# A change to a kernel

A Trainium2 kernel in Tile. Each change is traced through the code before it is run; then its result is given, and at the end why.

## The inputs

From the reference program:

~~~python
kernel_name = 'mk_adj_preln_d4_adj_256_188fe4'
~~~

The reference program's inputs, by name, type and shape:

~~~text
x: float32 [4096, 256]
adj: float32 [4096, 4096]
L0_gnn_W1: float32 [64, 256]
L0_gnn_W2: float32 [64, 64]
L0_gnn_W3: float32 [64, 256]
L0_gnn_U1: float32 [2, 256, 256]
L0_gnn_U2: float32 [2, 256, 256]
L0_gnn_ln_g: float32 [256]
L0_gnn_ln_b: float32 [256]
L1_gnn_W: float32 [256, 256]
L1_gnn_b: float32 [256]
L2_gnn_W: float32 [256, 256]
L2_gnn_a_l: float32 [4, 64]
L2_gnn_a_r: float32 [4, 64]
L3_gnn_weights: float32 [256, 256]
~~~

## The kernel

This version passes the check below. Parts that the changes do not touch are left out, as marked.

~~~python
from contextlib import ExitStack
from itertools import chain, islice
import concourse.bass as bass
import concourse.tile as tile
from concourse import mybir
from concourse._compat import with_exitstack
from concourse.masks import make_identity
F32 = mybir.dt.float32
BF16 = mybir.dt.bfloat16
I32 = mybir.dt.int32
U32 = mybir.dt.uint32
U8 = mybir.dt.uint8
# ... lines 13 to 15 left out
AX = mybir.AxisListType
# ... lines 17 to 19 left out
P = 128
N = 4096
D = 256
NB = N // P
DC = D // P
DA = 64
HEADS = 4
# ... lines 27 to 31 left out
MANTISSA = 23
# ... lines 33 to 37 left out
QUARTERS = 4
# ... lines 39 to 61 left out
):
    nc = tc.nc
    const = ctx.enter_context(tc.tile_pool(name="const", bufs=1))
# ... lines 65 to 88 left out
    def norm_stats(pool, src, n, mean, scale):
        nc.vector.tensor_reduce(mean, src, AX.X, ALU.add)
# ... lines 91 to 104 left out
    def transposed(pool, psum, src, tag, bufs=None):
# ... lines 106 to 111 left out
    CA = 8
    def load_adj(pool, ib):
        parts = []
        for c in range(0, NB, CA):
            t = pool.tile([P, CA, P], F32, name="adj", tag="adj")
            nc.sync.dma_start(t, adjt[ib, :, c : c + CA, :])
            parts.append(t)
        return parts
    def adj_product(acc, parts, v, own=None):
        for c in range(NB):
            nc.tensor.matmul(
                acc,
                parts[c // CA][:, c % CA, :],
# ... lines 125 to 130 left out
    def layer0_step(n, vf, va):
        with ExitStack() as st:
            kt_pool = st.enter_context(tc.tile_pool(name=f"kt{n}", bufs=1))
            e_pool = st.enter_context(tc.tile_pool(name=f"e{n}", bufs=2))
            adj_pool = st.enter_context(tc.tile_pool(name=f"adj{n}", bufs=3))
            sm = st.enter_context(tc.tile_pool(name=f"sm{n}", bufs=4))
            wk = st.enter_context(tc.tile_pool(name=f"wk{n}", bufs=2))
            one = st.enter_context(tc.tile_pool(name=f"one{n}", bufs=1))
            ps = st.enter_context(tc.tile_pool(name=f"ps{n}", bufs=2, space=PSUM))
# ... lines 140 to 147 left out
            def front(b, e):
# ... lines 149 to 158 left out
                for j in range(N // 512):
                    cols = slice(j * 512, (j + 1) * 512)
# ... lines 161 to 164 left out
                nc.vector.tensor_reduce(neg_max, e, AX.X, ALU.max, negate=True)
# ... lines 166 to 168 left out
            def diffuse(b):
                width = vf.shape[2]
                acc = ps1.tile([P, width], F32, name="pr")
                adj_product(acc, load_adj(adj_pool, b), vf, own=vf[:, b, :])
# ... lines 173 to 178 left out
            def last_kept(es, zs):
                rows = range(len(es))
                thr, t, s, w, u, steps = [], [], [], [], [], []
                for r in rows:
                    thr.append(sm.tile([P, 1], F32, name="thr"))
                    t.append(sm.tile([P, 1], F32, name="t"))
                    s.append(sm.tile([P, 1], F32, name="s"))
                    w.append(sm.tile([P, 1], F32, name="w"))
                    u.append(sm.tile([P, 1], F32, name="u"))
                    steps.append(sm.tile([P, MANTISSA], F32, name="steps"))
# ... lines 189 to 255 left out
            def close(b, xf, xa):
# ... lines 257 to 261 left out
                for i, (vt, u) in enumerate(parts):
# ... lines 263 to 306 left out
    l0 = layer0.enter_context(tc.tile_pool(name="l0", bufs=1))
# ... lines 308 to 311 left out
    wu = [[weights(l0, u[n], f"wu{i}{n}") for n in range(2)] for i, u in enumerate((u1t, u2t))]
    g_all, b_all = across(l0, ln_g, "g_all"), across(l0, ln_b, "b_all")
    with tc.tile_pool(name="h0", bufs=1) as hp:
        h0 = hp.tile([P, NB, D + 1], F32, name="h0")
        nc.vector.memset(h0[:, :, D : D + 1], 1.0)
        with tc.tile_pool(name="x0", bufs=1) as xp, tc.tile_pool(name="x0s", bufs=4) as xs:
            x0 = xp.tile([P, NB, D], F32, name="x0")
            for q in range(4):
                bs = slice(q * NB // 4, (q + 1) * NB // 4)
# ... lines 321 to 325 left out
    with tc.tile_pool(name="v1", bufs=1) as vp:
        xf1 = vp.tile([P, NB, D], F32, name="xf1")
        xa1 = vp.tile([P, NB, D], F32, name="xa1")
        for q in range(4):
            bs = slice(q * NB // 4, (q + 1) * NB // 4)
# ... lines 331 to 336 left out
    for q in range(4):
        bs = slice(q * NB // 4, (q + 1) * NB // 4)
# ... lines 339 to 351 left out
    def convolution(name, w_d, own, finish, bias_d=None):
        with ExitStack() as st:
            vp = st.enter_context(tc.tile_pool(name=f"{name}v", bufs=1))
            adj_pool = st.enter_context(tc.tile_pool(name=f"{name}adj", bufs=12))
            sm = st.enter_context(tc.tile_pool(name=f"{name}sm", bufs=4))
            wk = st.enter_context(tc.tile_pool(name=f"{name}wk", bufs=3))
            ps = st.enter_context(tc.tile_pool(name=f"{name}ps", bufs=2, space=PSUM))
# ... lines 359 to 362 left out
            for b in range(NB):
                acc = ps.tile([P, D], F32, name="acc")
                adj_product(acc, load_adj(adj_pool, b), v, own=v[:, b, :] if own else None)
# ... lines 366 to 377 left out
    with ExitStack() as st:
        vp = st.enter_context(tc.tile_pool(name="gatv", bufs=1))
        sm = st.enter_context(tc.tile_pool(name="gatsm", bufs=4))
        wk = st.enter_context(tc.tile_pool(name="gatwk", bufs=2))
        adj_pool = st.enter_context(tc.tile_pool(name="gatadj", bufs=2))
        mask_pool = st.enter_context(tc.tile_pool(name="gatmask", bufs=10))
        one = st.enter_context(tc.tile_pool(name="gatone", bufs=1))
        ps = st.enter_context(tc.tile_pool(name="gatps", bufs=2, space=PSUM))
# ... lines 386 to 392 left out
        def put(b, pv):
            nc.scalar.copy(wh[:, b, :, :DK], pv.rearrange("p (h d) -> p h d", h=HEADS))
            for score, a in ((sl, al_all), (sr, ar_all)):
                prod = wk.tile([P, HEADS, DK], F32, name="prod")
                nc.vector.tensor_mul(prod.rearrange("p h d -> p (h d)"), pv, a)
                nc.vector.tensor_reduce(score[:, b, :], prod, AX.X, ALU.add)
# ... lines 399 to 403 left out
        for rg in range(N // R):
            b0 = rg * RB
            masks = []
            for g in range(NB // CG):
                at = adj_pool.tile([P, RB, CG, P], F32, name="at")
# ... lines 409 to 424 left out
                masks.append(m)
# ... lines 426 to 437 left out
            for r in range(RB):
# ... lines 439 to 441 left out
                nc.vector.tensor_reduce(top[:, r, :], pm, AX.X, ALU.max)
# ... lines 443 to 451 left out
            for name, src in (("steep_all", steep), ("flat_all", flat)):
# ... lines 453 to 462 left out
                rows.append(t)
# ... lines 464 to 508 left out
    convolution("last", last_w, False, finish3)
# ... lines 510 to 530 left out
):
    nc = tc.nc
    const = ctx.enter_context(tc.tile_pool(name="const", bufs=1))
# ... lines 534 to 558 left out
    for n in range(2):
        names = ("goal", "t", "hi", "room", "extra")
        ends.append({k: const.tile([P, NB], F32, name=f"end_{k}{n}") for k in names})
# ... lines 562 to 577 left out
    CA = NB // QUARTERS
    def load_adj(pool, ib):
        parts = []
        for c in range(0, NB, CA):
            t = pool.tile([P, CA, P], F32, name="adj", tag="adj")
            nc.sync.dma_start(t, adjt[ib, :, c : c + CA, :])
            parts.append(t)
        return parts
    def listed_columns(marks, room, ps):
        flat = marks.rearrange("p l q b -> p (l q b)")
        for q in range(QUARTERS):
            own = q * (NB + CA)
            nc.vector.memset(flat[:, own : own + (P + 1) * (CA - 1) + 1 : P + 1], 0.0)
        keys, ramp = room[:, : CA * P], room[:, CA * P : 2 * CA * P]
        nc.gpsimd.iota(
            ramp.rearrange("p (l i) -> p l i", i=P),
            pattern=[[P, CA], [1, P]],
# ... lines 595 to 598 left out
        for half in range(2):
            cols = slice(half * 4 * P, (half + 1) * 4 * P)
# ... lines 601 to 604 left out
            nc.vector.scalar_tensor_tensor(
                keys[:, cols],
# ... lines 607 to 613 left out
        used = 2 * CA * P
        def some(shape, dtype=F32):
            nonlocal used
            width = 1
            for k in shape:
                width *= k
            t = room[:, used : used + width]
            used += width
            if len(shape) > 1:
                t = t.rearrange("p (k b) -> p k b", b=shape[-1])
            return t.bitcast(dtype)
        lists = some([CAP])
        for k in range(0, CAP, 8):
            nc.vector.max(lists[:, k : k + 8], keys)
            nc.vector.match_replace(keys, lists[:, k : k + 8], keys, 0.0)
            yield
        nc.vector.tensor_reduce(fits, keys, AX.X, ALU.max)
        nc.vector.tensor_scalar(fits, fits, 0.0, None, op0=ALU.is_equal)
        at = some([CHUNKS, NB])
# ... lines 633 to 635 left out
        first = some([1])
        for q in range(QUARTERS):
            nc.vector.memset(first[q * 32 : (q + 1) * 32], q * float(N // QUARTERS))
        none = some([CHUNKS, NB])
        nc.vector.tensor_scalar(none, at, 0.0, 2.0 * N, op0=ALU.is_equal, op1=ALU.mult)
        nc.vector.tensor_scalar(at, at, -1.0, 0.0, op0=ALU.add, op1=ALU.max)
        nc.vector.tensor_scalar(at, at, first, None, op0=ALU.add)
        place = some([CHUNKS, NB], U32)
# ... lines 644 to 647 left out
        chunk_i = some([CHUNKS, NB], U32)
        nc.vector.tensor_scalar(chunk_i, place, 7, None, op0=ALU.logical_shift_right)
        chunk = some([CHUNKS, NB])
# ... lines 651 to 653 left out
        base = some([CHUNKS, NB])
# ... lines 655 to 681 left out
    l0 = layer0.enter_context(tc.tile_pool(name="l0", bufs=1))
    e_pool = layer0.enter_context(tc.tile_pool(name="e", bufs=4))
    sm = layer0.enter_context(tc.tile_pool(name="sm", bufs=4))
    wk = layer0.enter_context(tc.tile_pool(name="wk", bufs=2))
    ps = layer0.enter_context(tc.tile_pool(name="ps", bufs=2, space=PSUM))
# ... lines 687 to 689 left out
    for i in range(2):
        x0.append(e_pool.tile([P, N], F32, name="e").rearrange("p (b d) -> p b d", d=D))
# ... lines 692 to 715 left out
    marks = l0.tile([P, CA, QUARTERS, NB], F32, name="marks")
# ... lines 717 to 728 left out
    def some(steps, k):
        for _ in zip(range(k), steps):
            pass
    def along(*lines):
        lines = [iter(line) for line in lines]
        while lines:
            for line in list(lines):
                try:
                    next(line)
                except StopIteration:
                    lines.remove(line)
    def by_turns(*lines):
        lines = [iter(line) for line in lines]
        while lines:
            for line in list(lines):
                try:
                    next(line)
                except StopIteration:
                    lines.remove(line)
                else:
                    yield
    def beside(line, *others):
        for _ in line:
            for other in others:
                next(other, None)
    def key_place(b):
        return slice(b // 4 % 2 * DA, (b // 4 % 2 + 1) * DA), slice((b // 8 * 4 + b % 4) * P, (b // 8 * 4 + b % 4 + 1) * P)
    def keys(pkq, vt):
        for i, w in enumerate((w33.rearrange("p k r m -> p k (r m)"), wq)):
# ... lines 758 to 769 left out
    def guess(n, pm):
# ... lines 771 to 778 left out
        for lo, hi in ((0, 1), (1, 8)):
# ... lines 780 to 783 left out
                    py = ps.tile([P, 512], F32, name="py", tag="pmisc")
# ... lines 785 to 799 left out
            bs = slice(4 * lo, 4 * hi)
# ... lines 801 to 815 left out
            nc.vector.scalar_tensor_tensor(v, y, 3.5, v, op0=ALU.mult, op1=ALU.min)
            nc.vector.scalar_tensor_tensor(minus_guesses[n][:, bs], mu, -1.0, v, op0=ALU.mult, op1=ALU.subtract)
            yield
    def front(h0, kt, xs):
        pw = ps.tile([P, 4, P], F32, name="pw", tag="pmisc")
        for k in range(DC):
            nc.tensor.transpose(pw[:DA, k, :], w1[:, k, :], ident)
        w1_t = xs.tile([DA, DC, P], F32, name="w1_t")
        nc.scalar.copy(w1_t, pw[:DA, :DC, :])
        for k in range(DC):
            nc.tensor.matmul(
                pw[:, 2 + k, :], w1_t[:, k, :], w22.rearrange("p r m -> p (r m)"), start=True, stop=True
            )
        nc.scalar.copy(wq, pw[:, 2:, :])
        pm = ps1.tile([P, 512], F32, name="pm", tag="pr")
        spread_, scale, shift = (xs.tile([P, NB, k], F32, name=f"x_{k}{i}") for i, k in enumerate((2, 1, 1)))
        turned, pls = {}, {}
        LAG = 6
        def relu(b):
            if b % 4 == 0:
                group = slice(b, b + 4)
                nc.vector.scalar_tensor_tensor(
                    shift[:, group, 0], spread_[:, group, 0], -1.0, scale[:, group, 0], op0=ALU.mult, op1=ALU.mult
                )
            nc.scalar.activation(
                h0[:, b, :], x0[b // 16][:, b % 16, :], AF.Relu, bias=shift[:, b, :], scale=scale[:, b, :]
            )
        for i in range(NB + LAG + 4):
            o = i - LAG
            if i < NB:
                six = sm.tile([P, 6], F32, name="six")
                nc.vector.bn_stats(six, x0[i // 16][:, i % 16, :])
                nc.vector.bn_aggr(spread_[:, i, :], six)
                if i % 4 == 3:
                    group = slice(i - 3, i + 1)
                    var = sm.tile([P, 4], F32, name="var4")
                    nc.vector.tensor_scalar_add(var, spread_[:, group, 1], LN_EPS)
                    nc.gpsimd.tensor_tensor(scale[:, group, 0], var, minus_half[:, :4], op=ALU.pow)
            if 0 <= o + 1 < NB:
                relu(o + 1)
            if 0 <= o < NB:
                if o % 2 == 0:
                    pls[o // 2] = ps.tile([P, 2, 512], F32, name="pl")
                pt = pls[o // 2][:, o % 2, :256].rearrange("p (k i) -> p k i", k=DC)
                for k in range(DC):
                    nc.tensor.transpose(pt[:, k, :], h0[:, o, k * P : (k + 1) * P], ident)
                turned[o] = xs.tile([P, DC, P], F32, name="vt", bufs=3)
                nc.scalar.copy(turned[o], pt)
            if 0 <= o - 1 < NB:
                b = o - 1
                pkq = pls[b // 2][:, b % 2, 256:].rearrange("p (k i) -> p k i", k=2)
                keys(pkq, turned[b])
                half, place = key_place(b)
                nc.vector.tensor_copy(kt[half, place], pkq[half, 0, :])
                nc.vector.tensor_copy(near[:, b * P : (b + 1) * P], pkq[:, 1, :])
                if b % 4 == 3:
                    cols = slice((b - 3) * P, (b + 1) * P)
                    nc.sync.dma_start(q_d[0][:, cols], near[:, cols])
            if 0 <= o - 2 < NB and (o - 2) % 8 == 7:
                by_node(kt, (o - 2) // 8)
            if 0 <= o - 3 < NB and (o - 3) % 8 == 7:
                add_moments((o - 3) // 8, pm)
        guesses = guess(0, pm)
        next(guesses)
        return guesses
# ... lines 881 to 890 stand in the diff
    flip6@-1 flip7@-1 fill order early logits0@3 take6@-1 normalised@-3 attend6@-1 exps0@3 third fill logits1@3 take7@-1
    exps1@3 stood@-3 cut mix0 s0@3 laid@-3 s3@2 projected@-3 finish@-1 level@-2 mixed0 drop mix1 tabled@-3
    r0@3 r3@2 attend7@-1 shifted@-2 fill first flip0 spread0 flip1 take0 heads@-1 other1 s1@3 attend0 take1 r1@3 flip2 flip3
    take2 attend1 take3 flip4 attend2 flip5 fill
    """,
    )
    LAST = (
        """
    opened take4@-1 maxima level@-2 spread1@-1 flip6@-1 attend3@-1 take5@-1 attend4@-1 flip7@-1 finish@-1
    normalised@-3 take6@-1 attend5@-1 shifted@-2 stood@-3 take7@-1 attend6@-1 laid@-3 attend7@-1 heads@-1 other1 opened@1
    projected@-3 normalised@-2 tabled@-3 mix0 mixed0 spread0 mix1 stood@-2 level@-1 laid@-2 shifted@-1
    projected@-2 tabled@-2 normalised@-1 stood@-1 laid@-1 projected@-1 tabled@-1
    """,
        """
    maxima spread1@-1 finish@-1 level@-1 shifted@-1 normalised@-1 stood@-1 laid@-1 projected@-1 tabled@-1
    """,
    )
    def layer0_step(n, va, kt, own, extra=None):
        end, minus_guess = ends[n], minus_guesses[n]
        state = [{} for _ in range(NB)]
        def small(name, width=1, bufs=None):
            return sm.tile([P, width], F32, name=name, bufs=bufs)
        def logits(b, half):
            s = state[b]
            if half == 0:
                s["sums"] = small("sums", 4)
                s["qb"] = wk.tile([P, P], F32, name="qb")
                nc.sync.dma_start(s["qb"], q_d[n][:, b * P : (b + 1) * P])
            s["pl"] = []
            for j in (2 * half, 2 * half + 1):
                pl = ps.tile([P, 2, 512], F32, name="pl")
                for r in range(2):
                    rows = slice(r * DA, (r + 1) * DA)
                    nc.tensor.matmul(
                        pl[:, r, :],
                        s["qb"][rows],
                        kt[rows, j * 512 : (j + 1) * 512],
                        start=True,
                        stop=True,
                    )
                s["pl"].append((j, pl))
        def exponentials(b):
            s = state[b]
            if "e" not in s:
                s["e"] = e_pool.tile([P, N], F32, name="e")
            for j, pl in s["pl"]:
                nc.scalar.activation(
                    s["e"][:, j * 1024 : (j + 1) * 1024],
                    pl.rearrange("p r c -> p (r c)"),
                    AF.Exp,
                    bias=minus_guess[:, b : b + 1],
                    accum_out=s["sums"][:, j : j + 1],
                )
        def evaluate(b, k, funcs=(AF.Sign, AF.Relu)):
            s = state[b]
            width = PART if k < 2 else N
            if AF.Sign in funcs:
                s["signs"], s["gap"] = small("signs"), small("gap")
                s.setdefault("at", ones)
            for func in funcs:
                nc.scalar.activation(
                    unread[:, :width],
                    s["e"][:, :width],
                    func,
                    bias=s["at"],
# ... lines 956 to 1093 left out
        def listing(b):
            first = state[b]["best"].rearrange("p k m -> p (k m)")
            rest = wk.tile([P, SEG * 8], F32, name="rest")
            listed = tops[:, b % 4, 1:]
            for k in range(0, LIST, 8):
                src = rest if k else first
# ... lines 1100 to 1105 left out
        def decide(b):
            s, col = state[b], slice(b, b + 1)
# ... lines 1108 to 1121 left out
            last = end["t"][:, col]
            nc.vector.tensor_reduce(last, kept, AX.X, ALU.min)
            yield
            nc.vector.tensor_tensor(last, last, hi, op=ALU.min)
            yield
            extra = end["extra"][:, col]
            nc.vector.scalar_tensor_tensor(
                kept, listed, last, out_, op0=ALU.is_equal, op1=ALU.mult, accum_out=extra
            )
            yield
            s["drop"] = small("drop", 8)
            nc.vector.tensor_scalar(s["drop"], eights, extra, last, op0=ALU.is_lt, op1=ALU.mult)
            yield
        def cut(b):
            s, last = state[b], end["t"][:, b : b + 1]
            s["held"] = small("held")
            nc.vector.scalar_tensor_tensor(
                s["e"], s["e"], last, s["e"], op0=ALU.is_ge, op1=ALU.mult, accum_out=s["held"]
            )
        def drop(b):
            s = state[b]
            nc.vector.match_replace(s["e"][:, ::-1], s["drop"], s["e"][:, ::-1], 0.0)
        def kept(b):
            s, col = state[b], slice(b, b + 1)
            ra = s["ra"] = small("ra")
            nc.vector.scalar_tensor_tensor(
                ra, end["extra"][:, col], end["t"][:, col], s["held"], op0=ALU.mult, op1=ALU.subtract
            )
            yield
            nc.vector.reciprocal(ra, ra)
            yield
            nc.vector.tensor_scalar_mul(ra, ra, -1.0)
            yield
        def verify():
            ok = found[:, n, :]
            nc.vector.tensor_add(ok, end["room"], end["hi"])
            nc.vector.tensor_scalar(ok, ok, 0.0, None, op0=ALU.is_gt)
            w = l0.tile([P, NB], F32, name="w")
            nc.vector.tensor_tensor(w, least, end["t"], op=ALU.is_lt)
            nc.vector.tensor_mul(ok, ok, w)
            nc.vector.tensor_reduce(w, eighth, AX.X, ALU.max)
            nc.vector.tensor_tensor(w, w, end["t"], op=ALU.is_lt)
            nc.vector.tensor_mul(ok, ok, w)
            nc.vector.tensor_scalar(w, end["extra"], 8.0, None, op0=ALU.is_le)
            nc.vector.tensor_mul(ok, ok, w)
            for bound_, op in ((1e-25, ALU.is_gt), (1e28, ALU.is_lt)):
                nc.vector.tensor_scalar(w, end["goal"], bound_, None, op0=op)
                nc.vector.tensor_mul(ok, ok, w)
        def flip(b, g):
            s = state[b]
            pt = ps.tile([P, 4, P], F32, name="pat", tag="pmisc")
            for k in range(4):
                c = 4 * g + k
                nc.tensor.transpose(pt[:, k, :], s["e"][:, c * P : (c + 1) * P], ident)
            s["pt", g] = pt
        def take(b, g):
            s = state[b]
            at = s["at", g] = wk.tile([P, 4, P], F32, name="at", bufs=3)
            nc.scalar.copy(at, s["pt", g])
        def attend(b, g):
            s = state[b]
            if g == 0:
                s["pa"] = ps1.tile([P, D], F32, name="pa")
            for k in range(4):
                c = 4 * g + k
                nc.tensor.matmul(
                    s["pa"], s["at", g][:, k, :], va[:, c, :D], start=(c == 0), stop=(c == NB - 1)
                )
        def attended(b):
            s = state[b]
            s["xa"] = own.tile([P, D], F32, name="xa", bufs=2)
# ... lines 1193 to 1207 stand in the diff
                for k in range(DC):
                    nc.tensor.transpose(pt[:, 2 * v + k, :], src[:, k * P : (k + 1) * P], ident)
            state[b]["pt"] = pt
        def turned(b):
            zt = state[b]["zt"] = own.tile([P, 4, P], F32, name="zt", bufs=2)
            nc.scalar.copy(zt, state[b]["pt"])
        def weighted(b, v):
            pu = ps1.tile([P, 2, D], F32, name="pu", tag="pr")
            for k in range(DC):
                nc.tensor.matmul(
                    pu.rearrange("p u d -> p (u d)"),
                    state[b]["zt"][:, 2 * v + k, :],
                    wu[1 - v][:, k].rearrange("p u d -> p (u d)"),
                    start=(k == 0),
                    stop=(k == DC - 1),
                )
            state[b]["pu"] = pu
        def store_h(b):
            rows = slice(b * P, (b + 1) * P)
            t = own.tile([P, 2, D + 1], F32, name="hu", bufs=2)
            nc.gpsimd.memset(t[:, 0, D:], 1.0)
            nc.scalar.copy(t[:, :, :D], state[b]["pu"])
            nc.sync.dma_start(far_d[rows, :], t[:, 0, :])
            nc.sync.dma_start(near_d[rows, :], t[:, 1, :D])
        def copy_xa(b):
            t = state[b]["hu"] = own.tile([P, 2, D + 1], F32, name="hu", bufs=2)
            nc.scalar.copy(t[:, 0, :D], state[b]["pu"][:, 0, :])
        def store_xa(b):
            rows, t = slice(b * P, (b + 1) * P), state[b]["hu"]
            nc.vector.tensor_add(t[:, 1, :D], va[:, b, :], state[b]["pu"][:, 1, :])
            nc.sync.dma_start(heads_d[rows, :], t[:, 0, :D])
            nc.sync.dma_start(base_d[rows, :], t[:, 1, :D])
        def next_keys_pe(b):
            pkq = state[b]["pkq"] = ps1.tile([P, 2, P], F32, name="pkq", tag="pr")
            keys(pkq, state[b]["zt"])
        def next_keys(b, queries=None):
            cols, pkq = slice(b * P, (b + 1) * P), state[b]["pkq"]
            half, place = key_place(b)
            nc.scalar.copy(kt1[half, place], pkq[half, 0, :])
            q = own.tile([P, P], F32, name="q", bufs=2)
            nc.scalar.copy(q, pkq[:, 1, :])
            nc.sync.dma_start(q_d[1][:, cols], q)
            if queries is not None:
                nc.scalar.copy(queries[:, cols], q)
        def reach(d, k):
            s = state[d]
            ac = s["ac"] = own.tile([P, CHUNKS + 1, P], F32, name="ac", bufs=3)
            if k == 0:
                nc.sync.dma_start(ac[:, CHUNKS, :], adjt[d, :, d, :])
                for i in range(CHUNKS):
                    gather(ac[:, i, :], adj_rows, adj_row[:, i, d : d + 1])
                nc.sync.dma_start(adjc_d[d], ac)
            else:
                nc.sync.dma_start(ac, adjc_d[d])
            s["vg"] = gathered(extra, mixed_d if k else far_d, d, D + 1)
        def mix(d, k):
            s = state[d]
            j = NB * k + d + 2
            if j < NB or NB + 2 <= j < 2 * NB:
                reach(j % NB, k)
            s["pr"] = ps1.tile([P, D if k else D + 1], F32, name="pr")
            sparse_product(s["pr"], s["ac"], s["vg"], True)
        def mixed(d, k):
            s, rows = state[d], slice(d * P, (d + 1) * P)
            by, part = rdeg[:, d : d + 1], s["part"]
            if k == 0:
# ... lines 1274 to 1276 left out
                nc.vector.scalar_tensor_tensor(t, s["pr"][:, :D], by, part, op0=ALU.mult, op1=ALU.add)
# ... lines 1278 to 1282 left out
            nc.vector.scalar_tensor_tensor(
                s["h"], s["pr"], by, part, op0=ALU.mult, op1=ALU.add, accum_out=total
# ... lines 1285 to 1289 left out
        def add_heads(b):
            s, rows = state[b], slice(b * P, (b + 1) * P)
# ... lines 1292 to 1302 left out
        def finish(d):
            s, rows = state[d], slice(d * P, (d + 1) * P)
# ... lines 1305 to 1313 left out
        def level(b):
            if two_ends(b):
                s = pairs[b] = {}
                two = s["two"] = small("two", 4).rearrange("p (r k) -> p r k", k=2)
                for r, d in enumerate(two_ends(b)):
                    six = small("six", 6)
                    nc.vector.bn_stats(six, state[d]["x1"])
                    nc.vector.bn_aggr(two[:, r, :], six)
                nc.vector.tensor_scalar_add(two[:, :, 1], two[:, :, 1], LN_EPS)
                s["scale"] = small("scale1", 2)
                nc.gpsimd.tensor_tensor(s["scale"], two[:, :, 1], minus_half[:, :2], op=ALU.pow)
        def shifted(b):
            if two_ends(b):
                s = pairs[b]
                s["shift"] = small("shift1", 2)
                nc.vector.scalar_tensor_tensor(
                    s["shift"], s["two"][:, :, 0], -1.0, s["scale"], op0=ALU.mult, op1=ALU.mult
                )
        def normalised(b):
            for r, d in enumerate(two_ends(b)):
                s, h = pairs[b], state[d]["x1"]
                nc.scalar.activation(
                    h, h, AF.Relu, bias=s["shift"][:, r : r + 1], scale=s["scale"][:, r : r + 1]
                )
        def stood(b):
            if two_ends(b):
                pt = pairs[b]["pt"] = ps.tile([P, 4, P], F32, name="pht", tag="pmisc")
                for k in range(4):
                    h = state[two_ends(b)[k // DC]]["x1"]
                    nc.tensor.transpose(pt[:, k, :], h[:, k % DC * P : (k % DC + 1) * P], ident)
        def laid(b):
            if two_ends(b):
                ht = pairs[b]["ht"] = own.tile([P, 4, P], F32, name="ht")
                nc.scalar.copy(ht, pairs[b]["pt"])
        def projected(b):
            if two_ends(b):
                pv = pairs[b]["pv"] = ps.tile([P, 2, D], F32, name="pv", tag="pmisc")
                for k in range(4):
                    nc.tensor.matmul(
                        pv[:, k // DC, :],
                        pairs[b]["ht"][:, k, :],
                        w_gcn[:, k % DC, :],
                        start=(k % DC == 0),
                        stop=(k % DC == DC - 1),
                    )
        def tabled(b):
            if two_ends(b):
                v = own.tile([P, 2, D], F32, name="v1", tag="ht")
                nc.scalar.copy(v, pairs[b]["pv"])
                rows = slice(two_ends(b)[0] * P, (two_ends(b)[0] + 2) * P)
                nc.sync.dma_start(v_d[0][rows, :].rearrange("(r p) d -> p r d", p=P), v)
        def pair(b):
            k, i = (0, b - 1) if b <= NB // 2 else (1, b - 1 - NB // 2)
            return [(2 * i + r, k) for r in range(2)] if n == 1 and 0 <= b and 0 <= i < NB // 2 else []
        def two_ends(b):
            return [d for d, k in pair(b) if k]
        lines, pairs = {}, {}
        def line(steps, b, k=None):
            if not 0 <= b < NB:
                return iter(())
            if (steps, b, k) not in lines:
                lines[steps, b, k] = steps(b) if k is None else steps(b, k)
            return lines[steps, b, k]
        def loaded(d, name, rows, bufs):
            t = state[d][name] = own.tile([P, D], F32, name=name, bufs=bufs)
            nc.sync.dma_start(t, rows[d * P : (d + 1) * P, :])
        def other(b, r):
            for d, k in pair(b)[r : r + 1]:
                loaded(d, "part", summed_d if k else near_d, 2)
# ... lines 1383 to 1388 stand in the diff
            if n == 1:
                other(b, 0)
                if 0 < b <= NB:
                    loaded(b - 1, "base", base_d, 1)
                for d in two_ends(b - 1):
                    loaded(d, "xb", x, 2)
        def some_maxima(b):
            beside(islice(line(segments, b), 8), line(bound, b + 1))
        def second(b):
            beside(line(update, b + 2, 1), line(bound, b + 1))
        def second_short(b):
            along(line(update, b + 2, 1), islice(line(bound, b + 1), 11))
        def maxima(b):
            late = chain(*[mixed(d, k) for d, k in pair(b - 1)[1:]])
            beside(line(segments, b), line(bound, b + 1), late)
            some(late, 9)
        def order(b):
            along(line(listing, b), line(bound, b + 1))
        def third(b):
            along(line(update, b + 2, 2), line(decide, b))
        def first(b):
            along(chain(line(aim, b + 3), line(update, b + 3, 0)), line(kept, b))
        def early(b):
            if b == -1:
                below(0)
                some(line(segments, 0), SEG)
        def of_block(f, *args):
            return lambda b: f(b, *args) if 0 <= b < NB else None
        def of_pair(f, r):
            return lambda b: [f(d, k) for d, k in pair(b)[r : r + 1]]
        calls = {
            "below": lambda b: below(b) if 0 < b < NB else None,
            "cut": of_block(cut),
            "drop": of_block(drop),
            "mark": lambda b: some(line(mark, b), 1),
            "attended": of_block(attended),
            "turn_pe": of_block(turn),
            "turn": of_block(turned),
            "keys_pe": of_block(next_keys_pe),
            "keys": of_block(next_keys),
            "xa_pe": of_block(weighted, 0),
            "h_pe": of_block(weighted, 1),
            "copy_xa": of_block(copy_xa),
            "store_xa": of_block(store_xa),
            "store_h": of_block(store_h),
            "other1": lambda b: other(b, 1),
            "heads": lambda b: some(line(add_heads, b), 9),
            "mix0": of_pair(mix, 0),
            "mix1": of_pair(mix, 1),
            "mixed0": lambda b: [some(mixed(d, k), 9) for d, k in pair(b)[:1]],
            "spread0": lambda b: [spread(d) for d in two_ends(b)[:1]],
            "spread1": lambda b: [spread(d) for d in two_ends(b)[1:]],
            "finish": lambda b: [finish(d) for d in two_ends(b)],
        }
        for f in (opened, early, some_maxima, second, second_short, maxima, order, third, first):
            calls[f.__name__] = f
        for f in (level, shifted, normalised, stood, laid, projected, tabled):
            calls[f.__name__] = f
        for k in range(4):
            for func in (AF.Sign, AF.Relu):
                calls[f"{'sr'[func == AF.Relu]}{k}"] = of_block(evaluate, k, (func,))
        for h in range(2):
            calls[f"logits{h}"] = of_block(logits, h)
            calls[f"exps{h}"] = of_block(exponentials)
        for g in range(8):
            calls[f"flip{g}"] = of_block(flip, g)
            calls[f"take{g}"] = of_block(take, g)
            calls[f"attend{g}"] = of_block(attend, g)
        tables = [[(w.split("@") + ["0"])[:2] for w in text.split()] for text in (ORDERS[n], *LAST)]
        def period(b, fill=(), pieces=(0, 0, 0, 0)):
            pieces = iter(pieces)
            for name, off in tables[max(b - NB + 1, 0)]:
                if name == "fill":
                    some(fill, next(pieces))
                else:
                    calls[name](b + int(off))
        def close(lists):
            last = NB - 1
# ... lines 1467 to 1472 stand in the diff
                flip(last, g)
                flip(last, g + 1)
                attend(last, g - 2)
                attend(last, g - 1)
                take(last, g)
                take(last, g + 1)
                by_node(kt1, g // 2 - 2)
                add_moments(g // 2 - 2, pm)
            by_node(kt1, 2)
            attend(last, 6)
            attend(last, 7)
            add_moments(2, pm)
            attended(last)
            some(lists, 10)
            turn(last)
            turned(last)
            next_keys_pe(last)
            next_keys(last, near)
            by_node(kt1, 3)
            weighted(last, 0)
            add_moments(3, pm)
            copy_xa(last)
            store_xa(last)
            guesses = guess(1, pm)
            next(guesses)
            weighted(last, 1)
            store_h(last)
            verify()
            return guesses
        return period, verify, close
    with ExitStack() as st:
        s0 = st.enter_context(tc.tile_pool(name="s0", bufs=1))
        h0 = s0.tile([P, NB, D], F32, name="h0")
        kt0 = s0.tile([P, N // 2], F32, name="kt0")
        wu = []
        for i, u in enumerate((u1t, u2t)):
            wu.append(s0.tile([P, DC, 2, D], F32, name=f"wu{i}"))
            for n in range(2):
                nc.sync.dma_start(wu[i][:, :, 1 - n, :], u[n].rearrange("(c p) m -> p c m", p=P))
        with tc.tile_pool(name="front", bufs=1) as xs, tc.manual_schedule(engines=MANUAL):
            guesses = front(h0, kt0, xs)
        own = st.enter_context(tc.tile_pool(name="own0", bufs=1))
        adj_pool = st.enter_context(tc.tile_pool(name="adj0", bufs=4))
        with tc.manual_schedule(engines=MANUAL):
            period, verify, close = layer0_step(0, h0, kt0, own, adj_pool)
            for b in range(-3, NB):
                period(b, guesses, {-3: (0, 0, 3, 0), -2: (3, 9, 9, 9)}.get(b, (0, 0, 0, 0)))
            lists = listed_columns(marks, e_pool.tile([P, N], F32, name="e"), ps)
            guesses = close(lists)
    with ExitStack() as st:
        s1 = st.enter_context(tc.tile_pool(name="s1", bufs=1))
        vg_pool = st.enter_context(tc.tile_pool(name="vg1", bufs=3))
        va1 = s1.tile([P, NB, D], F32, name="va1")
        with tc.manual_schedule(engines=MANUAL):
            period, verify, close = layer0_step(1, va1, kt1, s1, vg_pool)
            fill = by_turns(guesses, lists)
            pieces = {-3: (0, 0, 6, 0), -2: (6, 4, 0, 1), -1: (0, 2, 0, 99)}
            for b in range(-3, NB + 2):
                period(b, fill, pieces.get(b, (0, 0, 0, 0)))
                if b == -1:
                    for q in range(8):
                        bs = slice(q * NB // 8, (q + 1) * NB // 8)
                        nc.sync.dma_start(va1[:, bs, :], blocks(heads_d)[:, bs, :])
            verify()
    layer0.close()
    HW = HEADS * (DK + 1)
    TW = HW + HEADS
    MANUAL = {ENGINES.DVE, ENGINES.Activation, ENGINES.PE}
    table_d = dram.tile([N + 1, TW], F32, name="table_d")
    steep_d = dram.tile([NB, HEADS, P], F32, name="steep_d")
    for table, width in ((v_d[1], D), (table_d, TW)):
        nc.sync.dma_start(table[N : N + 1, :], zeros[:, :width])
    res = ctx.enter_context(tc.tile_pool(name="res", bufs=1))
    bias = across(res, gcn_b, "bias")
    w_last = weights(res, last_w, "w_last")
    w_gat = res.tile([P, DC, D + 2 * HEADS], F32, name="w_gat")
    nc.sync.dma_start(w_gat[:, :, :D], gat_wt.rearrange("(c p) m -> p c m", p=P))
    for k, a_d in enumerate((gat_al, gat_ar)):
        a_all = across(res, a_d, f"a_all{k}")
        prod = res.tile([P, DC, HEADS, DK], F32, name=f"prod{k}")
        for c in range(DC):
            nc.vector.tensor_mul(prod[:, c].rearrange("p h d -> p (h d)"), w_gat[:, c, :D], a_all)
            nc.vector.tensor_reduce(
                w_gat[:, c, D + k * HEADS : D + (k + 1) * HEADS], prod[:, c], AX.X, ALU.add
            )
    xr = res.tile([P, NB, D], F32, name="xr")
    masks = res.tile([P, NB, CHUNKS + 1, P], BF16, name="masks")
    spread_ = res.tile([P, NB, 2], F32, name="spread_")
    scale = res.tile([P, NB], F32, name="scale")
    shift = res.tile([P, NB], F32, name="shift")
    scores = res.tile([P, NB, 2 * HEADS], F32, name="scores")
    steep = res.tile([P, NB, HEADS], F32, name="steep")
    class Projection:
        def __init__(self, sm, wk, ps, w, put, group, width=D):
            self.group = group
            self.sm, self.wk, self.ps, self.w, self.put, self.width = sm, wk, ps, w, put, width
            self.tiles = {}
        def stats(self, b):
            six = self.sm.tile([P, 6], F32, name="six")
            nc.vector.bn_stats(six, xr[:, b, :])
            nc.vector.bn_aggr(spread_[:, b, :], six)
            if b % self.group < self.group - 1:
                return
            bs = slice(b + 1 - self.group, b + 1)
            var = self.sm.tile([P, self.group], F32, name="var")
            nc.vector.tensor_scalar_add(var, spread_[:, bs, 1], LN_EPS)
            if self.group > 1:
                nc.gpsimd.tensor_tensor(scale[:, bs], var, minus_half[:, : self.group], op=ALU.pow)
                return
            y, t = scale[:, bs], self.sm.tile([P, 1], F32, name="t")
            bits = self.sm.tile([P, 1], U32, name="bits")
            nc.vector.tensor_scalar(bits, var.bitcast(U32), 1, None, op0=ALU.logical_shift_right)
# ... lines 1585 to 1590 left out
        def shifts(self, b):
            if b % self.group == 0:
                bs = slice(b, b + self.group)
# ... lines 1594 to 1624 left out
    with ExitStack() as st:
        adj_pool = st.enter_context(tc.tile_pool(name="gcnadj", bufs=6))
        sm = st.enter_context(tc.tile_pool(name="gcnsm", bufs=4))
        wk = st.enter_context(tc.tile_pool(name="gcnwk", bufs=3))
        ps = st.enter_context(tc.tile_pool(name="gcnps", bufs=2, space=PSUM))
# ... lines 1630 to 1650 left out
        second = Projection(sm, wk, ps, w_gat, put, 1, D + 2 * HEADS)
        LAG = 2
        with tc.manual_schedule(engines=MANUAL):
            for b in range(NB + LAG + 3):
# ... lines 1655 to 1659 left out
                if b < NB:
                    ac = adj_pool.tile([P, CHUNKS + 1, P], F32, name="ac")
                    nc.sync.dma_start(ac, adjc_d[b])
                    vg = gathered(adj_pool, v_d[0], b)
                if 0 <= o < NB:
                    second.normalise(o)
                if 0 <= o - 1 < NB:
                    second.product(o - 1)
                if 0 <= o - 3:
                    across_targets(o - 3)
                if 0 <= o < NB:
                    second.turned(o)
# ... lines 1672 to 1674 left out
                if 0 <= o - 1 < NB:
                    second.store(o - 1)
                if b < NB:
# ... lines 1678 to 1687 left out
                    second.stats(b)
        nc.vector.tensor_reduce(
            mild, scores.rearrange("p b k -> p (b k)"), AX.X, ALU.max, apply_absolute_value=True
        )
        nc.vector.tensor_scalar(mild, mild, SCORE_MAX, None, op0=ALU.is_le)
    with ExitStack() as st:
        tab_pool = st.enter_context(tc.tile_pool(name="gattab", bufs=5))
        u_pool = st.enter_context(tc.tile_pool(name="gatu", bufs=2))
        sm = st.enter_context(tc.tile_pool(name="gatsm", bufs=4))
        wk = st.enter_context(tc.tile_pool(name="gatwk", bufs=3))
        ps = st.enter_context(tc.tile_pool(name="gatps", bufs=2, space=PSUM))
        third = Projection(sm, wk, ps, w_last, to_table(wk, v_d[1]), 2)
        state = [{} for _ in range(NB)]
# ... lines 1701 to 1739 left out
        def attended(b):
# ... lines 1741 to 1758 left out
        def elu(b):
# ... lines 1760 to 1764 left out
            third.stats(b)
        with tc.manual_schedule(engines=MANUAL):
            for b in range(NB + LAG + 2):
# ... lines 1768 to 1771 left out
                if turning:
                    attended(b - 2)
# ... lines 1774 to 1777 left out
                if 0 <= o < NB:
                    third.normalise(o)
                if 0 <= o - 1 < NB:
                    third.product(o - 1)
# ... lines 1782 to 1786 left out
                if 0 <= o < NB:
                    third.turned(o)
# ... lines 1789 to 1795 left out
                if 0 <= o + 1 < NB:
                    third.shifts(o + 1)
# ... lines 1798 to 1802 left out
                if 0 <= o - 2 < NB:
                    third.store(o - 2)
                if summed:
                    attend(b - 1, 3)
    with tc.tile_pool(name="check", bufs=1) as cp, tc.tile_pool(name="checkp", bufs=1, space=PSUM) as pp:
# ... lines 1808 to 1812 left out
        nc.vector.tensor_reduce(rows, good, AX.X, ALU.add)
# ... lines 1814 to 1818 left out
    with ExitStack() as st:
        adj_pool = st.enter_context(tc.tile_pool(name="lastadj", bufs=6))
        wk = st.enter_context(tc.tile_pool(name="lastwk", bufs=3))
        ps = st.enter_context(tc.tile_pool(name="lastps", bufs=2, space=PSUM))
        for b in range(NB):
            ac = adj_pool.tile([P, CHUNKS + 1, P], F32, name="ac")
            nc.sync.dma_start(ac, adjc_d[b])
            acc = ps.tile([P, D], F32, name="acc")
            sparse_product(acc, ac, gathered(adj_pool, v_d[1], b), False)
# ... lines 1828 to 1839 left out
def kernel(
    x,
    adj,
# ... lines 1843 to 1855 left out
):
# ... lines 1857 to 1859 left out
    given = {
        "x": x,
        "adjt": np.asarray(adj).reshape(NB, P, NB, P).transpose(0, 3, 2, 1),
# ... lines 1863 to 1878 left out
    for name, a in given.items():
        a = np.ascontiguousarray(a)
        arrays[f"in_{name}"] = a
        args.append(nc.dram_tensor(f"in_{name}", a.shape, mybir.dt.from_np(a.dtype), kind="ExternalInput").ap())
# ... lines 1883 to 1887 left out
~~~

## The check

Each version is built for the chip and then run in the instruction-level simulator with its race detector on. The run must end, and the outputs must be finite and agree with the reference within bounds. A version can fail by a data race, a semaphore race, a deadlock, NaN or inf, wrong values, a read of memory that it has not written, or a refusal by the build. The simulator fills memory that was never written with NaN and refuses most reads of bytes that still belong to an earlier tile. Tile gives a tile its slot at its first write; tiles of one tag take their slots in the order in which the code first writes them, while other ready work may be reordered; a deadlock over slots is found when the kernel is built.

## Change 1, to the kernel above

~~~diff
--- before.py
+++ after.py
@@ -881,10 +881,10 @@
     ORDERS = (
         """
     opened below attend2@-1 s1@2 some_maxima flip4@-1 r1@2 flip5@-1 attend3@-1 take4@-1 take5@-1 flip6@-1
-    second attend4@-1 take6@-1 attend5@-1 mark s2@2 mark maxima fill flip7@-1 attend6@-1 take7@-1 r2@2 attend7@-1
-    order early logits0@3 attended@-1 mark turn_pe@-1 third fill turn@-1 exps0@3 keys_pe@-1 logits1@3 cut
-    keys@-1 exps1@3 xa_pe@-1 s0@3 mark r0@3 drop copy_xa@-1 s3@2 store_xa@-1 flip0 mark flip1 mark
-    take0 h_pe@-1 take1 fill first r3@2 flip2 attend0 mark mark attend1 store_h@-1 take2 flip3 take3 fill
+    second attend4@-1 take6@-1 attend5@-1 mark@-1 s2@2 maxima fill flip7@-1 attend6@-1 take7@-1 r2@2 attend7@-1
+    order early logits0@3 attended@-1 mark@-1 turn_pe@-1 third fill turn@-1 exps0@3 keys_pe@-1 logits1@3 cut
+    keys@-1 exps1@3 xa_pe@-1 s0@3 mark@-1 r0@3 drop copy_xa@-1 s3@2 store_xa@-1 flip0 flip1
+    take0 h_pe@-1 take1 fill first r3@2 flip2 attend0 mark@-1 attend1 store_h@-1 take2 flip3 take3 fill
     """,
         """
     below second_short take4@-1 maxima opened s2@2 attend3@-1 attend4@-1 take5@-1 spread1@-1 r2@2 attend5@-1
@@ -1193,15 +1193,17 @@
             nc.scalar.mul(s["xa"], s["pa"], s["ra"])
         def mark(b):
             for q in range(QUARTERS):
-                for part in (slice(0, CA // 2), slice(CA // 2, CA)):
-                    nc.vector.tensor_reduce(
-                        marks[:, part, q, b],
-                        state[b]["adj"][q][:, part, :],
-                        AX.X,
-                        ALU.max,
-                        apply_absolute_value=True,
-                    )
-                    yield
+                nc.vector.tensor_reduce(marks[:, :, q, b], state[b]["any"][q], AX.X, ALU.max)
+                yield
+        def merge(b):
+            state[b]["any"] = []
+            for part in state[b]["adj"]:
+                nc.gpsimd.scalar_tensor_tensor(part, part, 2.0**126, part, op0=ALU.mult, op1=ALU.mult)
+                two = extra.tile([P, CA, P // 2], F32, name="two", tag="two", bufs=2)
+                nc.gpsimd.tensor_tensor(two, part[:, :, : P // 2], part[:, :, P // 2 :], op=ALU.add)
+                four = extra.tile([P, CA, P // 4], F32, name="four", tag="four", bufs=8)
+                nc.gpsimd.tensor_tensor(four, two[:, :, : P // 4], two[:, :, P // 4 :], op=ALU.add)
+                state[b]["any"].append(four)
         def turn(b):
             pt = ps.tile([P, 4, P], F32, name="pt", tag="pmisc")
             for v, src in enumerate((state[b]["xa"], va[:, b, :])):
@@ -1383,6 +1385,7 @@
         def opened(b):
             if n == 0 and 0 <= b < NB:
                 state[b]["adj"] = load_adj(extra, b)
+                merge(b)
             if n == 1 and b in (0, NB // 2 + 1):
                 reach(0, b // (NB // 2))
                 reach(1, b // (NB // 2))
@@ -1467,6 +1470,7 @@
             for g in range(4):
                 cols = slice(g * 1024, min((g + 1) * 1024, last * P))
                 nc.sync.dma_start(near[:, cols], q_d[1][:, cols])
+            some(line(mark, last), 9)
             some(lists, 1)
             pm = ps.tile([P, 2, 512], F32, name="pl").rearrange("p r c -> p (r c)")
             for g in (4, 6):
~~~

### Trace

1. The diff, hunk by hunk.
 - `ORDERS[0]`: `mark` tokens of the current block become `mark@-1`, and there are fewer of them.
 - `mark`: each step reduces `state[b]["any"][q]` into `marks[:, :, q, b]`. Steps per block fall from 8 to 4, and the absolute-value flag goes.
 - `merge` (new): GpSimd squares each adjacency part in place, then makes `two` [P, 8, 64] (tag `two`, 2 slots) and `four` [P, 8, 32] (tag `four`, 8 slots) in pool `extra`.
 - `opened`: calls `merge(b)` after the load when `n == 0`.
 - `close`: adds `some(line(mark, last), 9)` before `some(lists, 1)`.

2. Do the tokens drive each generator exactly four times? The new text has `mark@-1` after `attend5@-1`, after `attended@-1`, after `s0@3` and after `attend0`, so four per period. `some(steps, 1)` is `zip(range(1), steps)`. The range is drawn first, so one item is taken and the second round ends before touching `steps`. `mark` yields after each of `QUARTERS = 4` reductions. Four tokens give q = 0, 1, 2, 3, all executed, none lost.

3. First, middle and last trips. Layer 0 runs `for b in range(-3, NB)`, that is -3 to 31.
 - Periods -3 to 0 ask for `mark` of blocks -4 to -1. `line` returns `iter(())` for those, and nothing happens.
 - Period 1 marks block 0; period 17 marks block 16; period 31 marks block 30.
 - Block 31 is left to `close`, where `some(line(mark, last), 9)` draws all four items and stops.
 Every column `marks[:, :, q, b]` for b = 0..31 is therefore written.

4. Could `lists` read `marks` before block 31 is in? `listed_columns` is a generator, so creating it emits nothing. Layer 0's periods receive `guesses` as `fill`, not `lists`. The first step of `lists` is `some(lists, 1)` in `close`, directly after the added line. The diagonal-block `memset` into `flat` is in that generator, so it also follows the marks. A late mark cannot restore a cleared entry.

5. Are names resolved correctly? `merge` uses `extra`, the parameter of `layer0_step`, and layer 0 passes `adj_pool`. `decide` assigns its own local `extra`, which does not touch the closure. `some` and `line` inside `close` are the outer helper and the local function. `state[b]["any"]` is set in `opened` in period b, and its first use is in period b+1. `opened` is the first token of `ORDERS[0]`, and for layer 0 `tables[max(b - NB + 1, 0)]` is always index 0. The write comes first.

6. Does another reader still want the raw adjacency, now overwritten by the in-place square? Among printed lines, `state[b]["adj"]` was read only by the old `mark`. `reach` reloads `adjt` and `adj_rows` from DRAM, and the later layers use `adjc_d`. Lines 956 to 1093 are left out; no printed line shows a reader there.

7. Shapes and engine legality. `part` is [P, 8, 128]; both halves are [P, 8, 64], equal to `two`. Halves of `two` are [P, 8, 32], equal to `four`. Reducing X gives [P, 8], equal to `marks[:, :, q, b]`. All GpSimd operands are SBUF tiles in F32, and PSUM is not touched. GpSimd `tensor_tensor` is used elsewhere in printed code. `scalar_tensor_tensor` on GpSimd is a new pairing; the Trainium skill does not say whether that opcode is accepted there. This remains a modest open risk of a refusal.

8. Are GpSimd steps ordered against one another? The skill's GPSIMD page warns that consecutive Pool instructions are no barrier between Q7 cores, a hazard when one core reads partitions another wrote. Here every operand spans partitions 0 to 127 with only the free dimension sliced, so each core reads its own 16 partitions. Tile also tracks the read-after-write on `part`, `two` and `four`, and emits the semaphores for DVE reading `four`.

9. Slots.
 - `adj`, 4 slots: the load of block b+1 waits until GpSimd has finished with block b's parts. That merge waits only for its own load and `two`/`four` slots.
 - `two`, 2 slots: the third `two` waits for the reader of the first, an earlier GpSimd instruction.
 - `four`, 8 slots: blocks b and b+1 take all eight. Block b+2 is opened at the start of period b+2 and needs block b's slots, whose readers are the four marks issued on DVE in period b+1. Those are earlier in the DVE order.

 Can the `store_h` memset on GpSimd close a cycle? It may sit behind `merge(b)`, which needs the DMA of block b, `merge(b-1)` and marks of b-2. None of these waits for `hu` of block b-1 or later. No cycle appears.

10. Arithmetic: does `(a * 2**126) * a` keep the nonzero test? Zero stays zero. A negative entry becomes positive, so the sums cannot cancel and the dropped absolute value is covered. For an entry of 1 the value is 2^126. Two coinciding entries give 2^127, and three give 3·2^126, still below the fp32 limit. Four equal to 1, at offsets i, i+32, i+64 and i+96 for one source and block, give 2^128, which is infinity. So would any entry of magnitude 2 or more. The input values are not shown. The kernel keeps only short lists of sources per target block (`CAP`, `CHUNKS`), so the adjacency is sparse and four exact coincidences are improbable, while a normalised adjacency lies far below the limit. Small entries survive: 1e-4 gives about 1e-8 · 8.5e37. The overflow stays a possibility, not a finding.

11. What consumes the new magnitudes? `flat` has its own-block columns cleared, then keys are built in a loop whose inner lines are left out. The old marks were absolute maxima of arbitrary size, and the printed end is `scalar_tensor_tensor(keys[:, cols], ...)` beside an integer `ramp`, consistent with a nonzero test. The comparison itself is unprinted.

12. Space. The pool grows by 2 × 2 KiB for `two` and 8 × 1 KiB for `four`, 12 KiB per partition, only while layer 0's pools are open. Layer 0 then holds `h0` 32, `kt0` 8, `wu` 8, adjacency 16 and the new 12, plus the small `own` tiles. Layer 1 replaces these with `va1` 32, three `ac`, three gathered tiles and its own smalls, plausibly a similar sum. `const`, `l0` and `CHUNKS` are left out, so the total cannot be formed; a refusal for space is possible but not shown.

13. Weighing. Control flow, slot turnover, last-block handling and shapes all hold. The riskiest new access is the delayed read of `four` across a period. It is closed by `bufs=8` together with `mark@-1`, and for the last block by `some(line(mark, last), 9)` ahead of `some(lists, 1)`. The residual risks, in order, are a build refusal (the 12 KiB or the GpSimd opcode) and overflow on dense coincidences. The forecast is a pass.

Verdict before the run: it passes the check (chance of passing: 73 in 100).

### Result

The version was refused by the build.

~~~text
ValueError: I-1178: Engine Pool is invalid for TensorScalarPtr instruction. Must be DVE. A scalar_tensor_tensor runs only on the Vector engine (DVE), and the compiler refuses the program. Use nc.vector.scalar_tensor_tensor
  line 1523, in fast_layers: period(b, guesses, {-3: (0, 0, 3, 0), -2: (3, 9, 9, 9)}.get(b, (0, 0, 0, 0)))
  line 1467, in period: calls[name](b + int(off))
  line 1388, in opened: merge(b)
  line 1201, in merge: nc.gpsimd.scalar_tensor_tensor(part, part, 2.0**126, part, op0=ALU.mult, op1=ALU.mult)
~~~

## Trying a fix

Step 7 found this: its open opcode risk is the refusal. Pool is invalid for the `TensorScalarPtr` that `nc.gpsimd.scalar_tensor_tensor(part, part, 2.0**126, part, ...)` in `merge` builds. It is the only such printed call. The repair must form scaled squares from other GpSimd instructions.

~~~diff
--- before.py
+++ after.py
@@ -1199,5 +1199,6 @@
             state[b]["any"] = []
             for part in state[b]["adj"]:
-                nc.gpsimd.scalar_tensor_tensor(part, part, 2.0**126, part, op0=ALU.mult, op1=ALU.mult)
+                nc.gpsimd.tensor_scalar_mul(part, part, 2.0**62)
+                nc.gpsimd.tensor_tensor(part, part, part, op=ALU.mult)
                 two = extra.tile([P, CA, P // 2], F32, name="two", tag="two", bufs=2)
                 nc.gpsimd.tensor_tensor(two, part[:, :, : P // 2], part[:, :, P // 2 :], op=ALU.add)
~~~

Scaling by 2**62 and then squaring gives a*a*2**124, still positive for ordinary nonzero entries; four coinciding ones sum to 2**126, below infinity. Both steps stay on GpSimd, in place, with each core on its own partitions and no new tile. The risks are that the builder also refuses an immediate scalar multiply on Pool, and that the 12 KiB for `two` and `four` does not fit. The message names only `scalar_tensor_tensor`, so a pass is likelier. Chance of passing: 75 in 100.

The patched version was refused by the build.

~~~text
ValueError: Not enough space for pool "adj0" with 28 kb per partition, max_allocated=0 in MemoryType.SB. There was 18.09375 kb per partition left
  Pool allocated at kernel.py:1520
  line 1890, in kernel: graph_layers(tc, *args, out)
  line 1841, in graph_layers: fast_layers(tc, *given, wrong)
~~~

### A second try, on top of the first

The opcode fault is gone; the first try's patch got past it, and the space fault that step 12 left open now shows. Pool `adj0` holds four `adj` slots of 8 x 128 x 4 bytes, 16 KiB, two `two` slots of 8 x 64 x 4, 4 KiB, and eight `four` slots of 8 x 32 x 4, 8 KiB: the 28 kb of the message, where 18.09375 kb are left. The change added 12 KiB with room for about 2. With the four `adj` slots kept, this repair is to fit within 2 KiB while keeping eight slots for the delayed marks. The sums can be folded inside `part`, whose raw values have no further printed reader, down to 16 columns; the last fold writes `four` as 8 x 8 x 4 bytes. An element of `four` then sums 16 entries, so the scale must drop for sixteen ones to stay finite.

~~~diff
--- before.py
+++ after.py
@@ -1199,10 +1199,10 @@
             state[b]["any"] = []
             for part in state[b]["adj"]:
-                nc.gpsimd.tensor_scalar_mul(part, part, 2.0**62)
+                nc.gpsimd.tensor_scalar_mul(part, part, 2.0**60)
                 nc.gpsimd.tensor_tensor(part, part, part, op=ALU.mult)
-                two = extra.tile([P, CA, P // 2], F32, name="two", tag="two", bufs=2)
-                nc.gpsimd.tensor_tensor(two, part[:, :, : P // 2], part[:, :, P // 2 :], op=ALU.add)
-                four = extra.tile([P, CA, P // 4], F32, name="four", tag="four", bufs=8)
-                nc.gpsimd.tensor_tensor(four, two[:, :, : P // 4], two[:, :, P // 4 :], op=ALU.add)
+                for w in (P // 2, P // 4, P // 8):
+                    nc.gpsimd.tensor_tensor(part[:, :, :w], part[:, :, :w], part[:, :, w : 2 * w], op=ALU.add)
+                four = extra.tile([P, CA, P // 16], F32, name="four", tag="four", bufs=8)
+                nc.gpsimd.tensor_tensor(four, part[:, :, : P // 16], part[:, :, P // 16 : P // 8], op=ALU.add)
                 state[b]["any"].append(four)
         def turn(b):
~~~

`adj0` now needs 16 + 8 x 0.25 = 18 KiB, under 18.09375. Each fold writes exactly the range of its first input and reads a disjoint second one. Sixteen ones sum to 16 x 2**120 = 2**124, finite. Slots turn over as before: `adj` after the last fold, `four` after marks already issued. What remains is padding in the pool, a space or slot fault hidden until now, and a left-out consumer sensitive to the size of the marks; a pass is likelier. Chance of passing: 80 in 100.

The patched version passed the check.

The pass confirms that both refusals are gone in the check; the patched version was not run on a chip. The patch cures the fault and keeps the GpSimd squaring and delayed marks. It gives up `two` and the scale 2**126, and issues six GpSimd instructions per part instead of three. No run tested the scale 2**60 alone. "Each fold writes exactly the range of its first input" fails for the last fold, which writes `four`. "The repair must form scaled squares from other GpSimd instructions" is too strict: the message itself offers `nc.vector.scalar_tensor_tensor`, so that is needed only to keep the squaring on GpSimd.

## Why change 1 failed

The rule that decides the case comes from the first message: `scalar_tensor_tensor` is for the Vector engine alone. Before the change, every printed call of it was on `nc.vector`. Shapes, slots and data play no part in that refusal.

The second refusal has its own rule: a pool reserves, for each tag, its slot count times its largest tile, and the sum must fit in what the pools already open leave. Before the change `adj0` held only its four `adj` slots in printed code, 16 KiB, and so fitted. The opcode refusal came first, while `opened` was being traced, and hid the space fault.

On a chip. The build refuses this version, so no program exists and nothing reaches a chip.

The trace in hindsight. Step 7 named the right instruction, then called it "a modest open risk of a refusal", and step 13 still forecast a pass. The printed code gave a warning: every printed `scalar_tensor_tensor` in the passing kernel is on `nc.vector`, while the printed Pool compute is `iota`, `memset` and `tensor_tensor`. That is a strong hint, not proof; the rule itself comes from the message.

Step 12's 12 KiB growth recounts correctly, and the second run shows that it does not fit. The step rightly said that the total could not be formed from printed lines, so that refusal was not decidable by reading.

The overflow of step 10 is moved, not removed: in the patched version sixteen coinciding ones stay finite, but an entry of magnitude 16 or more still gives infinity.

To carry over. When a change puts an instruction on GpSimd, check that exact opcode's engine rule before anything else; a legal `tensor_tensor` there does not make `scalar_tensor_tensor` legal, which the message confines to the Vector engine. Then count the new tiles' slots against the space left: one refusal can hide the next.
